# A change to a kernel

A Trainium2 kernel in Tile. Each change is traced through the code before it is run; then its result is given, and at the end why.

## The inputs

The reference program's inputs, by name, type and shape:

~~~text
x: float32 [16, 256, 256]
ctx_1024: float32 [16, 120, 256]
g_xattn: float32 [1]
g_ffn: float32 [1]
L0_xattn_pe: float32 [512, 64]
L0_xattn_W_in: float32 [256, 256]
L0_xattn_b_in: float32 [256]
L0_xattn_g_ln: float32 [256]
L0_xattn_beta_ln: float32 [256]
L0_xattn_Wp1: float32 [64, 320]
L0_xattn_bp1: float32 [320]
L0_xattn_Wp2: float32 [320, 256]
L0_xattn_bp2: float32 [256]
L0_xattn_a: float32 [1]
L0_xattn_g1: float32 [256]
L0_xattn_be1: float32 [256]
L0_xattn_W1a: float32 [256, 512]
L0_xattn_b1a: float32 [512]
L0_xattn_W1b: float32 [512, 256]
L0_xattn_b1b: float32 [256]
L0_xattn_g2: float32 [256]
L0_xattn_be2: float32 [256]
L0_xattn_W2a: float32 [256, 512]
L0_xattn_b2a: float32 [512]
L0_xattn_W2b: float32 [512, 256]
L0_xattn_b2b: float32 [256]
L0_ffn_Wm: float32 [256, 256]
L0_ffn_bm: float32 [256]
L0_ffn_expert_emb: float32 [32, 16]
L0_ffn_W1: float32 [16, 32, 128]
L0_ffn_b1: float32 [16, 128]
L0_ffn_W2: float32 [16, 128, 32]
L0_ffn_b2: float32 [16, 32]
L0_ffn_Wo: float32 [256, 256]
L0_ffn_bo: float32 [256]
~~~

## The kernel

This version passes the check below.

~~~python
from contextlib import ExitStack
from functools import partial
from itertools import chain
import concourse.bass as bass
import concourse.tile as tile
from concourse import mybir
from concourse.masks import make_identity
from concourse._compat import with_exitstack
FP = mybir.dt.float32
FR = mybir.dt.float32r
I32 = mybir.dt.int32
AF = mybir.ActivationFunctionType
ALU = mybir.AluOpType
AX = mybir.AxisListType
PSUM = bass.MemoryType.PSUM
DRAM = bass.MemoryType.DRAM
P = 128
B, L, D = 16, 256, 256
S = 120
SH = S // 2
LF = 512
DPOS = 64
DP1 = DPOS + D
DFF = 2 * D
NM = DFF // P
H, HD, E, I = 8, 32, 16, 128
NT = B * L // P
NB = 8
TB = 512
EPS = 1e-5
PW = 320
CH = 8
NK = D // CH
KST = 3 * HD + 2
GE = 2
AHEAD = 3
LOG2E = 1.4426950408889634
MAGIC = 1.5 * 2**23 + 127
EXP2 = (-0.00132646, 0.00967162, -0.05550735, 0.2402224, -0.69314698)
NH = 4
N1 = 4
BY_SCALAR = 8, 0, 0
FINISH = 8 * 3 * D
ROUTE = 8 * P + 12 * TB + 7 * TB + 4 * P
MLP = 8 * P + 24 * TB + 12 * NM * D
IDLE = 2 * TB
PARTS = 1, 1, 1
HALVES = ("turn", "first", "turn", "first"), ("conv", "second", "conv", "second")
SHARES = ("gpsimd", 0, 3), ("vector", 3, 2), ("vector", 5, 3)
AT = 5, 7
RATE = 2
LATE = 0
SPARSE = 2
LAG = 2
LOAD = E + 2
LASTS = 20, 20
SWITCH = 20, 16
COLS, at = {}, 0
for name, n in (
    ("bp1", 3), ("bp2", 2), ("g1", 2), ("be1", 2), ("b1a", 4), ("g2", 2), ("be2", 2), ("b2a", 4),
    ("bm", 2), ("b2", 16), ("a", 1), ("g_xattn", 1), ("g_ffn", 1),
):
    COLS[name] = at
    at += n
NCOL = at
ROWS_Z = {n: i * D for i, n in enumerate(("b_in", "g_ln", "beta_ln"))}
ROWS = {n: i * D for i, n in enumerate(("b1b", "b2b", "bo"))}
NROW = 3 * D
@with_exitstack
def block_kernel(
    ctx: ExitStack, tc, x, ctx_t, pe_t, cols, rows_z, rows, W_in, Wp1, Wp2, W1a, W1b, W2a, W2b,
    Wm, emb, W1, b1, W2, Wo, out,
):
    nc = tc.nc
    dram = ctx.enter_context(tc.tile_pool(name="dram", bufs=1, space=DRAM))
    base = ctx.enter_context(tc.tile_pool(name="base", bufs=1))
    const = ctx.enter_context(tc.tile_pool(name="const", bufs=1))
    small = ctx.enter_context(tc.tile_pool(name="small", bufs=2))
    x_tiles = x.rearrange("(t p) d -> p t d", p=P)
    out_tiles = out.rearrange("(t p) d -> p t d", p=P)
    cv = const.tile([P, NCOL], FP, name="cv")
    ident = const.tile([P, P], FP, name="ident")
    rev = const.tile([P, E], FP, name="rev")
    Y = const.tile([P, NT, D], FP, name="Y")
    mv1 = const.tile([P, NT, 2], FP, name="mv1")
    mv2 = const.tile([P, NT, 2], FP, name="mv2")
    mv3 = const.tile([P, NT, 2], FP, name="mv3")
    def col(name, i=0, n=P):
        c = COLS[name] + i
        return cv[0:n, c : c + 1]
    def scalar(name, func):
        t = const.tile([P, 1], FP, name=f"s_{name}")
        nc.scalar.activation(t, col(name), func)
        return t
    def split(hi, lo, src, scale, eng=None):
        eng = eng or nc.vector
        eng.tensor_scalar(hi, src, scale, None, ALU.mult)
        nc.vector.scalar_tensor_tensor(lo, src, scale, hi.bitcast(FP), ALU.mult, ALU.subtract)
    def rsqrt_eps(name, v, n, parts=P, twice=False, pool=small):
        m = 2 * n if twice else n
        ve, r, t = (
            pool.tile([P, m], FP, name=f"{name}_{k}", tag=f"{name}_{k}", bufs=2)[0:parts]
            for k in ("ve", "r", "t")
        )
        nc.vector.tensor_scalar(ve[:, 0:n], v, EPS, None, ALU.add)
        if twice:
            nc.vector.tensor_scalar(ve[:, n:], v, 1 + EPS, EPS * EPS, ALU.mult, ALU.add)
        nc.vector.tensor_scalar(
            t.bitcast(I32), ve.bitcast(I32), 1, None, ALU.arith_shift_right
        )
        nc.vector.tensor_scalar(
            r.bitcast(I32), t.bitcast(I32), -1.0, float(0x5F3759DF), ALU.mult, ALU.add
        )
        for _ in range(3):
            nc.vector.scalar_tensor_tensor(t, r, -0.5, r, ALU.mult, ALU.mult)
            nc.vector.tensor_tensor(t, t, ve, ALU.mult)
            nc.vector.scalar_tensor_tensor(r, t, 1.5, r, ALU.add, ALU.mult)
        return r
    def stats(mv, i, src, parts=P):
        st = small.tile([P, 6], FP, name="bn", tag="bn", bufs=4)[0:parts]
        nc.vector.bn_stats(st, src)
        nc.vector.bn_aggr(mv[0:parts, i, :], st)
    def normed(dst, src, mv, t0, r, by_scalar):
        mean = mv[:, t0 : t0 + 4, 0]
        if by_scalar:
            off = small.tile([P, 4], FP, name="off", tag="off", bufs=4)
            nc.vector.scalar_tensor_tensor(off, mean, -1.0, r, ALU.mult, ALU.mult)
        for j in range(4):
            c = slice(j, j + 1)
            if by_scalar:
                nc.scalar.activation(
                    dst[:, j, :], src[:, j, :], AF.Identity, bias=off[:, c], scale=r[:, c]
                )
            else:
                nc.vector.tensor_scalar(
                    dst[:, j, :], src[:, j, :], mean[:, c], r[:, c], ALU.subtract, ALU.mult
                )
    def parted(dst, src, row, n):
        for j in range(0, 4, 4 // n):
            k = slice(j, j + 4 // n)
            nc.gpsimd.tensor_tensor(
                dst[:, k, :], src[:, k, :], row.unsqueeze(1).to_broadcast([P, 4 // n, D]), ALU.add
            )
    def three(out, pairs):
        n = len(pairs)
        for i, ((l_hi, l_lo), (r_hi, r_lo)) in enumerate(pairs):
            for j, (l, r) in enumerate(((l_hi, r_hi), (l_hi, r_lo), (l_lo, r_hi))):
                nc.tensor.matmul(
                    out=out, lhsT=l, rhs=r, start=(i == 0 and j == 0),
                    stop=(i == n - 1 and j == 2),
                )
    def shift_through(ps, w, be, b, dst):
        for m in range(NM):
            for k in range(2):
                nc.tensor.matmul(
                    out=ps[:, m : m + 1], lhsT=w[:, k, bass.ts(m, P)], rhs=col(be, k),
                    start=(k == 0), stop=(k == 1),
                )
            yield
        c = COLS[b]
        nc.vector.tensor_tensor(dst, ps[:, 0:NM], cv[:, c : c + NM], ALU.add)
    def pair(pool, name, shape, bufs=1):
        return tuple(
            pool.tile(shape, FR, name=f"{name}_{k}", tag=f"{name}_{k}", bufs=bufs)
            for k in ("hi", "lo")
        )
    places = [None]
    def turn(job, bank):
        places.append(places.pop(0))
        job.nt = places[0] or pair(base, "nt", [P, 2, TB])
        for k in range(2):
            ps = bank("turn")
            for j in range(4):
                nc.tensor.transpose(ps[:, bass.ts(j, P)], job.n[:, j, bass.ts(k, P)], ident)
            hi, lo = (t[:, k] for t in job.nt)
            nc.scalar.copy(hi, ps)
            nc.vector.tensor_tensor(lo, ps, hi.bitcast(FP), ALU.subtract)
            yield 4 * P
    def project(ps, job, w, m):
        hi, lo = job.nt
        c = bass.ts(m, P)
        three(ps, [((w[0][:, k, c], w[1][:, k, c]), (hi[:, k], lo[:, k])) for k in range(2)])
    behind = {}
    def first(job, bank, w, b, bh, by_table):
        job.s = []
        for m in range(NM):
            ps = bank("first")
            project(ps, job, w, m)
            hi, lo = pair(s_in[0], "s", [P, TB], s_in[1])
            job.s.append((hi, lo))
            f = base.tile([P, TB], FP, name="silu", tag="silu", bufs=2)
            if by_table:
                nc.scalar.activation(hi, ps, AF.Silu, bias=b[:, m : m + 1])
                behind["act"] = nc.scalar.activation(f, ps, AF.Silu, bias=b[:, m : m + 1])
            else:
                nc.scalar.activation(f, ps, AF.Tanh, bias=bh[:, m : m + 1], scale=0.5)
                nc.vector.tensor_scalar(f, f, 0.5, 0.5, ALU.mult, ALU.add)
                nc.vector.scalar_tensor_tensor(f, ps, b[:, m : m + 1], f, ALU.add, ALU.mult)
                nc.vector.tensor_copy(hi, f)
            eng = nc.vector if by_table and m >= NM // 2 else nc.gpsimd
            ins = eng.tensor_tensor(lo, f, hi.bitcast(FP), ALU.subtract)
            if eng is nc.gpsimd:
                behind["pool"] = ins
            yield 6 * TB
    def second(job, bank, v, done, wide):
        s = job.s
        def part(ps, j2, j, k, halves, whole):
            c = bass.ts(2 * j2 + j, P)
            for i, (l, r) in halves:
                nc.tensor.matmul(
                    out=ps[:, j, :], lhsT=s[k][l][:, c], rhs=v[r][:, k],
                    start=(k == 0 and i == 0 and not (whole and j)),
                    stop=(k == NM - 1 and i == 2 and not (whole and not j)),
                )
        halves = tuple(enumerate(((0, 0), (0, 1), (1, 0))))
        def two():
            return bank("second").rearrange("p (j d) -> p j d", j=2)
        if wide:
            both = [two(), two()]
            for k in range(NM):
                for h in (halves[:2], halves[2:]):
                    for j in range(4):
                        part(both[j // 2], j // 2, j % 2, k, h, True)
                if k < NM - 1:
                    yield
            for j2 in range(2):
                done(j2, both[j2])
            yield
            return
        for j2 in range(2):
            ps = two()
            for j in range(2):
                for k in range(NM):
                    part(ps, j2, j, k, halves, False)
                if j == 0:
                    yield 3 * NM * D
            done(j2, ps)
            yield 3 * NM * D
    class Mlp2:
        def __init__(self, i):
            self.i = i
        def norms(self):
            t0 = 4 * self.i
            for j in range(4):
                stats(mv2, t0 + j, Y[:, t0 + j, :])
            self.r = rsqrt_eps("r2", mv2[:, t0 : t0 + 4, 1], 4)
        def prep(self):
            t0 = 4 * self.i
            self.x = base.tile([P, 4, D], FP, name="xr", tag="xr")
            nc.sync.dma_start(self.x, x_tiles[:, t0 : t0 + 4, :])
            self.n = base.tile([P, 4, D], FP, name="n", tag="n")
            normed(self.n, Y[:, t0 : t0 + 4, :], mv2, t0, self.r, self.i < BY_SCALAR[1])
            nc.vector.scalar_tensor_tensor(
                self.x, Y[:, t0 : t0 + 4, :], tgx, self.x, ALU.mult, ALU.add
            )
            parted(self.x, self.x, tb2b, PARTS[0])
        def first(self, bank):
            return first(self, bank, w2, b2f, b2h, self.i < 2)
        def second(self, bank):
            t0 = 4 * self.i
            def done(j2, ps):
                y = Y[:, t0 + 2 * j2 : t0 + 2 * j2 + 2, :]
                nc.vector.scalar_tensor_tensor(
                    y, ps, tgx, self.x[:, 2 * j2 : 2 * j2 + 2, :], ALU.mult, ALU.add
                )
                for j in (t0 + 2 * j2, t0 + 2 * j2 + 1):
                    stats(mv3, j, Y[:, j, :])
            return second(self, bank, v2, done, self.i < 2)
    def exp(d, y, m, p):
        nc.vector.tensor_scalar(y, d, LOG2E, -126.0, ALU.mult, ALU.max)
        nc.vector.tensor_scalar(m, y, MAGIC, None, ALU.add)
        nc.vector.scalar_tensor_tensor(y, m, MAGIC, y, ALU.subtract, ALU.subtract)
        nc.vector.tensor_scalar(m.bitcast(I32), m.bitcast(I32), 23, None, ALU.logical_shift_left)
        nc.vector.tensor_scalar(p, y, EXP2[0], EXP2[1], ALU.mult, ALU.add)
        nc.vector.tensor_tensor(p, p, y, ALU.mult)
        for c in EXP2[2:]:
            nc.vector.scalar_tensor_tensor(p, p, c, y, ALU.add, ALU.mult)
        nc.vector.scalar_tensor_tensor(y, p, 1.0, m, ALU.add, ALU.mult)
    NG = 4 * H
    grp = [P, NG, E]
    g_d = {}
    class Route:
        def __init__(self, i):
            self.i = i
        def norms(self):
            t0 = 4 * self.i
            self.r = rsqrt_eps("r3", mv3[:, t0 : t0 + 4, 1], 4)
        def prep(self):
            t0 = 4 * self.i
            y = Y[:, t0 : t0 + 4, :]
            self.n = base.tile([P, 4, D], FP, name="n", tag="n")
            normed(self.n, y, mv3, t0, self.r, self.i < BY_SCALAR[2])
            parted(y, y, tbo, PARTS[2])
        def first(self, bank):
            self.t = pair(route, "t", [P, 2, TB])
            self.td = dram.tile([2, 2, HD, 4, TB], FP, name="t_d", tag="t_d", bufs=2)
            for q in range(2):
                hi, lo = (t[:, q] for t in self.t)
                ps = bank("first")
                project(ps, self, wm, q)
                nc.scalar.activation(hi, ps, AF.Identity, bias=col("bm", q))
                nc.vector.scalar_tensor_tensor(
                    lo, ps, col("bm", q), hi.bitcast(FP), ALU.add, ALU.subtract
                )
                for k, t in enumerate((hi, lo)):
                    nc.sync.dma_start(
                        self.td[q, k].rearrange("r h t -> h r t"), t.bitcast(FP)
                    )
                yield 6 * TB
        def second(self, bank):
            ps = bank("second")
            pairs = [((bd[0][:, q], bd[1][:, q]), tuple(t[:, q] for t in self.t)) for q in range(2)]
            three(ps, pairs)
            lgt = route.tile([P, TB], FP, name="gt", tag="gt")
            nc.scalar.copy(lgt, ps)
            lg = bank("turn")
            for j in range(4):
                nc.tensor.transpose(lg[:, bass.ts(j, P)], lgt[:, bass.ts(j, P)], ident)
            lg = lg.rearrange("p (j q n) -> p j q n", j=4, q=2)
            lg = lg.rearrange("p j q (g e) -> p (j q g) e", e=E)
            def t3(name):
                return route.tile(grp, FP, name=name, tag=name)
            def t2(name):
                return small.tile([P, NG], FP, name=name, tag=name)
            def wide(t):
                return t.unsqueeze(2).to_broadcast(grp)
            top = t2("top")
            nc.vector.tensor_reduce(top, lg, AX.X, ALU.max)
            d = t3("d")
            nc.vector.tensor_tensor(d, lg, wide(top), ALU.subtract)
            yield 7 * TB
            c, one = t3("c"), t3("one")
            ex = t3("ex")
            if self.i:
                exp(d, ex, c, one)
                yield
            else:
                nc.scalar.activation(ex, d, AF.Exp)
            revb = rev.unsqueeze(1).to_broadcast(grp)
            nc.vector.scalar_tensor_tensor(c, d, 0.0, revb, ALU.is_equal, ALU.mult)
            k1 = t2("k1")
            nc.vector.tensor_reduce(k1, c, AX.X, ALU.max)
            nc.vector.tensor_tensor(one, c, wide(k1), ALU.is_equal)
            yield
            nc.vector.scalar_tensor_tensor(d, one, -3e38, d, ALU.mult, ALU.add)
            nc.vector.tensor_reduce(top, d, AX.X, ALU.max)
            nc.vector.tensor_tensor(c, d, wide(top), ALU.is_equal)
            yield
            nc.vector.tensor_tensor(c, c, revb, ALU.mult)
            nc.vector.tensor_reduce(k1, c, AX.X, ALU.max)
            yield
            total = t2("total")
            nc.vector.tensor_reduce(total, ex, AX.X, ALU.add)
            rden = t2("rden")
            nc.vector.reciprocal(rden, total)
            nc.vector.tensor_tensor(d, c, wide(k1), ALU.is_equal)
            nc.gpsimd.tensor_tensor(one, one, d, ALU.add)
            nc.gpsimd.tensor_tensor(ex, ex, one, ALU.mult)
            nc.gpsimd.tensor_tensor(ex, ex, wide(rden), ALU.mult)
            self.ex = ex
            yield
            yield
        def last(self, bank):
            ex = self.ex
            ps = bank("turn")
            for j in range(4):
                nc.tensor.transpose(
                    ps[:, bass.ts(j, P)],
                    ex[:, 8 * j : 8 * j + 8, :].rearrange("p h e -> p (h e)"), ident,
                )
            gt = route.tile([P, TB], FP, name="gt", tag="gt")
            nc.vector.tensor_copy(gt, ps)
            gd = dram.tile([P, TB], FP, name="g_d", tag="g_d", bufs=2)
            nc.sync.dma_start(gd, gt)
            g_d[self.i] = gd
            yield 4 * P
    def some(gen, n=1):
        for _ in range(n):
            next(gen, None)
    def load_stacks(i, td):
        for q in range(2):
            t = stacks[(2 * i + q) % 3]
            for part, n in ((0, 2), (2 * HD, 1)):
                src = bass.AP(
                    tensor=td.tensor, offset=td.offset + 2 * q * HD * 4 * TB,
                    ap=[[4 * TB, n * HD], [1, 4 * TB]],
                )
                nc.sync.dma_start(
                    t[part : part + n * HD].rearrange("p h t -> p (h t)").bitcast(FP), src
                )
    with ExitStack() as ph:
        banks = {
            name: ph.enter_context(tc.tile_pool(name=f"b_{name}", bufs=2, space=PSUM))
            for name in ("turn", "first", "second", "conv")
        }
        def bank(name):
            return banks[name].tile([P, TB], FP, name=f"b_{name}", tag=f"b_{name}")
        early = ph.enter_context(tc.tile_pool(name="early", bufs=2, side="right"))
        s_in = early, NM + 2
        cst = ph.enter_context(ExitStack())
        conv_p = cst.enter_context(tc.tile_pool(name="conv_p", bufs=1, side="right"))
        front_st = ph.enter_context(ExitStack())
        front = front_st.enter_context(tc.tile_pool(name="front", bufs=1))
        zn = conv_p.tile([S, (D + 1) * B], FP, name="zn")
        w1 = tuple(early.tile([P, 2, DFF], FR, name=f"w1_{k}", bufs=1) for k in ("hi", "lo"))
        v1 = tuple(early.tile([P, NM, D], FR, name=f"v1_{k}", bufs=1) for k in ("hi", "lo"))
        filt_d = dram.tile([D, 2 * PW], FP, name="filt_d")
        xs, hankel = {}, {}
        bc = early.tile([P, NROW], FP, name="bc", bufs=1)
        def row(name):
            return bc[:, ROWS[name] : ROWS[name] + D]
        def load_x(i):
            xs[i] = early.tile([P, 4, D], FP, name="xb", tag="xb", bufs=3)
            queue = nc.gpsimd if 2 <= i <= N1 else nc.sync
            queue.dma_start(xs[i], x_tiles[:, 4 * i : 4 * i + 4, :])
        def hank_tile():
            return conv_p.tile([P, CH * L], FP, name="hk", tag="hk", bufs=NH)
        def load_hankel(n):
            t = hank_tile()[0:S].rearrange("p (c l) -> p c l", c=CH)
            for par in range(2):
                src = bass.AP(
                    tensor=filt_d.tensor,
                    offset=filt_d.offset + n * CH * 2 * PW + par * PW,
                    ap=[[1, SH], [2 * PW, CH], [1, L]],
                )
                nc.sync.dma_start(t[par * SH : (par + 1) * SH], src)
            hankel[n] = t
        def staged(src, k, n, queue):
            t = early.tile([P, 4 * D], FP, name="stage", tag="stage", bufs=2)
            t = t.rearrange("p (k n) -> p k n", n=n)[:, 0:k]
            queue.dma_start(t, src)
            return t
        f1, f2, *f3 = (hank_tile() for _ in range(NH))
        s1 = f1[:, 0 : 3 * LF].rearrange("p (m l) -> p m l", m=3)
        window = f1[:, 3 * LF :]
        pe_sb = f2[0:DPOS, 0:LF]
        wp1 = f2[0:DPOS, LF : LF + DP1]
        wp2 = f2[:, LF + DP1 : LF + DP1 + 3 * D].rearrange("p (m d) -> p m d", m=3)
        nc.sync.dma_start(cv, cols)
        nc.sync.dma_start(pe_sb, pe_t)
        nc.sync.dma_start(wp1, Wp1)
        nc.sync.dma_start(wp2[:, 0:2, :], Wp2[0 : 2 * P, :].rearrange("(c p) n -> p c n", p=P))
        nc.sync.dma_start(wp2[0:DPOS, 2, :], Wp2[2 * P : DP1, :])
        w_in = front.tile([P, 2, D], FP, name="w_in")
        nc.scalar.dma_start(w_in, W_in.rearrange("(c p) n -> p c n", p=P))
        ctx_r = ctx_t.rearrange("(c p) n -> p c n", p=P)
        ctx_sb = [
            t[:, 8 * S * g : 8 * S * (g + 1)].rearrange("p (c n) -> p c n", c=2)
            for t, g in ((f3[0], 0), (f3[0], 1), (f3[1], 0), (f3[1], 1))
        ]
        def load_ctx(g):
            nc.scalar.dma_start(ctx_sb[g], ctx_r[:, :, bass.ts(g, 4 * S)])
        load_ctx(0)
        bz = front.tile([P, 3 * D], FP, name="bz")
        nc.scalar.dma_start(bz, rows_z.partition_broadcast(P))
        load_x(0)
        for g in (1, 2, 3):
            load_ctx(g)
        w1a = staged(W1a.rearrange("(c p) n -> p c n", p=P), 2, DFF, nc.sync)
        nc.scalar.dma_start(bc, rows.partition_broadcast(P))
        w1b = staged(W1b.rearrange("(c p) n -> p c n", p=P), NM, D, nc.sync)
        load_x(1)
        for t, step, start in ((window, 1, 0), (rev, -1, E)):
            nc.gpsimd.iota(
                t, pattern=[[step, t.shape[1]]], base=start, channel_multiplier=0,
                allow_small_or_imprecise_dtypes=True,
            )
        make_identity(nc, ident)
        ones = front.tile([P, 8 * TB // P], FR, name="ones")
        nc.gpsimd.memset(ones.bitcast(FP), 1.0)
        nc.scalar.copy(ones, ones.bitcast(FP))
        unit = dram.tile([P, 8 * TB // P], FP, name="unit")
        nc.scalar.dma_start(unit, ones.bitcast(FP))
        pick = front.tile([2 * HD, S], FR, name="pick")
        nc.gpsimd.memset(pick.bitcast(FP), 0.0)
        for k in (0, HD):
            nc.gpsimd.memset(pick[k : k + 1].bitcast(FP), 1.0)
        nc.scalar.copy(pick, pick.bitcast(FP))
        b_in = front.tile([2 * HD, D], FR, name="b_in")
        nc.vector.tensor_copy(b_in, bz[0 : 2 * HD, 0:D])
        low = slice(HD, 2 * HD)
        nc.vector.tensor_tensor(b_in[low], bz[low, 0:D], b_in[low].bitcast(FP), ALU.subtract)
        nc.gpsimd.memset(zn[:, D * B :], 0.0)
        filt = front.tile([P, 2, 2, PW], FP, name="filt")
        nc.gpsimd.memset(filt, 0.0)
        ea = scalar("a", AF.Exp)
        tgx = scalar("g_xattn", AF.Tanh)
        tgf = scalar("g_ffn", AF.Tanh)
        nea = const.tile([P, 1], FP, name="nea")
        nc.vector.tensor_scalar(nea, ea, -1.0, None, ALU.mult)
        nc.scalar.activation(window, window, AF.Exp, scale=nea)
        for m, n in enumerate((P, P, DPOS)):
            ps = bank("second")
            nc.tensor.matmul(
                out=ps[0:n], lhsT=wp1[:, m * P : m * P + n], rhs=pe_sb, start=True, stop=True
            )
            nc.scalar.activation(s1[0:n, m, :], ps[0:n], AF.Silu, bias=col("bp1", m, n))
        for c in range(2):
            ps = bank("conv")
            for m, n in enumerate((P, P, DPOS)):
                nc.tensor.matmul(
                    out=ps, lhsT=wp2[0:n, m, bass.ts(c, P)], rhs=s1[0:n, m, :],
                    start=(m == 0), stop=(m == 2),
                )
            for par in range(2):
                nc.vector.scalar_tensor_tensor(
                    filt[:, c, par, SH - 1 + par : SH - 1 + par + LF // 2],
                    ps.rearrange("p (m r) -> p r m", r=2)[:, par, :],
                    col("bp2", c),
                    window.rearrange("p (m r) -> p r m", r=2)[:, par, :],
                    ALU.add, ALU.mult,
                )
            nc.sync.dma_start(
                filt_d[bass.ts(c, P), :], filt[:, c].rearrange("p r w -> p (r w)")
            )
        for n in range(NH):
            load_hankel(n)
        zn3 = zn[:, 0 : D * B].rearrange("s (d b) -> s b d", b=B)
        def zrow(name, n):
            o = ROWS_Z[name]
            return bz[0:S, o : o + D].unsqueeze(1).to_broadcast([S, n, D])
        class Context:
            def __init__(self, half):
                self.half = half
            def product(self):
                self.mv = front.tile([P, 8, 2], FP, name="mvz", tag="mvz", bufs=2)
                self.ps = []
                for t in range(4):
                    ps = bank(HALVES[self.half][t]).rearrange("p (j d) -> p j d", j=2)
                    self.ps.append(ps)
                    for j in range(2):
                        out = ps[0:S, j, :]
                        nc.tensor.matmul(out=out, lhsT=pick, rhs=b_in, start=True, stop=False)
                        for k in range(2):
                            nc.tensor.matmul(
                                out=out,
                                lhsT=ctx_sb[2 * self.half + t // 2][
                                    :, k, bass.ts(2 * (t % 2) + j, S)
                                ],
                                rhs=w_in[:, k, :], start=False, stop=(k == 1),
                            )
                    for j in range(2):
                        stats(self.mv, 2 * t + j, ps[0:S, j, :], S)
            def norm(self):
                mean, var = (self.mv[0:S, :, k] for k in range(2))
                rz = rsqrt_eps("rz", var, 8, S, pool=front)
                off = front.tile([P, 8], FP, name="offz", tag="offz", bufs=2)[0:S]
                nc.vector.scalar_tensor_tensor(off, mean, -1.0, rz, ALU.mult, ALU.mult)
                z = f3[self.half][0:S].rearrange("p (b d) -> p b d", d=D)
                for j in range(8):
                    c = slice(j, j + 1)
                    nc.scalar.activation(
                        z[:, j, :], self.ps[j // 2][0:S, j % 2, :], AF.Identity, bias=off[:, c],
                        scale=rz[:, c],
                    )
                for eng, j, n in SHARES:
                    eng = getattr(nc, eng)
                    part = z[:, j : j + n, :]
                    eng.tensor_tensor(part, part, zrow("g_ln", n), ALU.mult)
                    eng.tensor_tensor(
                        zn3[:, 8 * self.half + j : 8 * self.half + j + n, :], part,
                        zrow("beta_ln", n), ALU.add,
                    )
        done_k = 0
        done_b = 0
        class Mlp1:
            def __init__(self, i):
                self.i = i
            def norms(self):
                i = self.i
                if i + 1 < NB and i + 1 not in xs:
                    load_x(i + 1)
                self.x = xb = xs.pop(i)
                t0 = 4 * i
                for j in range(4):
                    stats(mv1, t0 + j, xb[:, j, :])
                var = mv1[:, t0 : t0 + 4, 1]
                self.r = rsqrt_eps("r1", var, 4, twice=True)
            def prep(self):
                i, t0, xb, both = self.i, 4 * self.i, self.x, self.r
                self.n = early.tile([P, 4, D], FP, name="n1", tag="n1")
                normed(self.n, xb, mv1, t0, both[:, 4:8], i >= BY_SCALAR[0])
                normed(xb, xb, mv1, t0, both[:, 0:4], True)
                parted(xb, xb, row("b1b"), PARTS[1])
            def first(self, bank):
                return first(self, bank, w1, b1f, None, True)
            def second(self, bank):
                def done(j2, ps):
                    nonlocal done_b
                    xb = self.x[:, 2 * j2 : 2 * j2 + 2, :]
                    t = 4 * self.i + 2 * j2
                    y = Y[:, t : t + 2, :]
                    d = done_k * CH
                    if d:
                        nc.vector.tensor_tensor(
                            xb[:, :, 0:d], ps[:, :, 0:d], xb[:, :, 0:d], ALU.add
                        )
                        nc.gpsimd.tensor_tensor(
                            y[:, :, 0:d], xb[:, :, 0:d], y[:, :, 0:d], ALU.mult
                        )
                    if d < D:
                        nc.vector.tensor_tensor(y[:, :, d:], ps[:, :, d:], xb[:, :, d:], ALU.add)
                    done_b += 1
                return second(self, bank, v1, done, True)
        y4 = Y.rearrange("p (b h) d -> p h b d", h=2)
        turned = {}
        def conv_mm(k):
            hk = hankel.pop(k)
            ps = bank("conv").rearrange("p (g l) -> p g l", g=2)
            for g in range(2):
                for c in range(4):
                    d = k * CH + 4 * g + c
                    nc.tensor.matmul(
                        out=ps[bass.ts(c, 2 * B), g, :], lhsT=zn[:, d * B : (d + 2) * B],
                        rhs=hk[:, 4 * g + c, :], start=True, stop=True,
                    )
            t = conv_p.tile([P, 2, L], FP, name="cvs", tag="cvs", bufs=2)
            nc.scalar.copy(t, ps)
            turned[k] = t
            if k + NH < NK:
                load_hankel(k + NH)
        def conv_turn(k):
            nonlocal done_k
            t = turned.pop(k)
            ps = bank("turn")
            for h in range(2):
                for g in range(2):
                    nc.tensor.transpose(
                        ps[:, bass.ts(2 * h + g, P)], t[:, g, bass.ts(h, P)], ident
                    )
            v = ps.rearrange("p (h d b) -> p h b d", h=2, d=CH)
            b = done_b
            for h in range(2):
                y = y4[:, h, :, bass.ts(k, CH)]
                if b:
                    nc.vector.tensor_tensor(y[:, 0:b], v[:, h, 0:b], y[:, 0:b], ALU.mult)
                if b < B:
                    nc.vector.tensor_copy(y[:, b:], v[:, h, b:B])
            done_k += 1
        def conv():
            for k in range(NK):
                conv_mm(k)
                if k:
                    conv_turn(k - 1)
                yield
            conv_turn(NK - 1)
            yield
        b1f, b2f, b2h = (const.tile([P, NM], FP, name=n) for n in ("b1f", "b2f", "b2h"))
        def folded(t, g, be, b, w, f):
            for _ in shift_through(bank("first"), t, be, b, f):
                yield
            for k in range(2):
                split(w[0][:, k], w[1][:, k], t[:, k], col(g, k))
        m0 = Mlp1(0)
        fold = folded(w1a, "g1", "be1", "b1a", w1, b1f)
        parts = Context(0), Context(1)
        m0.norms()
        m0.prep()
        parts[0].product()
        parts[0].norm()
        parts[1].product()
        _ = [0 for _ in turn(m0, bank)]
        some(fold, 9)
        parts[1].norm()
        nc.scalar.copy(v1[0], w1b)
        nc.gpsimd.tensor_tensor(v1[1], w1b, v1[0].bitcast(FP), ALU.subtract)
        for _ in m0.first(bank):
            pass
        tb2b = const.tile([P, D], FP, name="tb2b")
        nc.vector.tensor_scalar(tb2b, row("b2b"), tgx, None, ALU.mult)
        tbo = const.tile([P, D], FP, name="tbo")
        nc.vector.tensor_scalar(tbo, row("bo"), tgf, None, ALU.mult)
        front_st.close()
        late = ctx.enter_context(tc.tile_pool(name="late", bufs=1))
        w2 = pair(late, "w2", [P, 2, DFF])
        v2 = pair(late, "v2", [P, NM, D])
        def halves(parts, src):
            with tc.issue_after(behind["act"].ins):
                nc.scalar.copy(parts[0], src)
            with tc.issue_after(behind["pool"].ins):
                nc.gpsimd.tensor_tensor(parts[1], src, parts[0].bitcast(FP), ALU.subtract)
        def early_weights():
            t = staged(W2a.rearrange("(c p) n -> p c n", p=P), 2, DFF, nc.gpsimd)
            yield from folded(t, "g2", "be2", "b2a", w2, b2f)
            nc.vector.tensor_scalar(b2h, b2f, 0.5, None, ALU.mult)
            yield
            t = staged(W2b.rearrange("(c p) n -> p c n", p=P), NM, D, nc.gpsimd)
            halves(v2, t)
            yield
        def units(t):
            nc.sync.dma_start(
                t[3 * HD : KST].rearrange("p h t -> p (h t)").bitcast(FP),
                unit.rearrange("(r p) c -> r (p c)", r=2),
            )
        def late_weights():
            for t in stacks[:2]:
                units(t)
            t = staged(Wm.rearrange("(c p) n -> p c n", p=P), 2, D, nc.sync)
            halves(wm, t)
            t = early.tile([P, 4 * D], FP, name="stage", tag="stage", bufs=2)
            t = t.rearrange("p (q c) -> p q c", c=P)[:, 0:2]
            nc.gpsimd.memset(t, 0.0)
            for q in range(2):
                for g in range(4):
                    nc.sync.dma_start(t[bass.ts(g, HD), q, bass.ts(4 * q + g, E)], emb)
            halves(bd, t)
            yield
            for q in range(2):
                ee = slice(8 * q, 8 * q + 8)
                t = early.tile([P, 4 * D], FP, name="stage", tag="stage", bufs=2)
                t = t.rearrange("p (e i) -> p e i", i=I)[0:KST]
                for g in range(3):
                    nc.sync.dma_start(t[bass.ts(g, HD)], W1[ee].rearrange("e h i -> h e i"))
                for k in range(2):
                    nc.sync.dma_start(
                        t[3 * HD + k : 3 * HD + k + 1], b1[ee].unsqueeze(0)
                    )
                w = wst[0:KST, ee]
                low = slice(2 * HD, KST)
                top = slice(3 * HD, 3 * HD + 1)
                with tc.issue_after(behind["act"].ins):
                    nc.scalar.copy(w, t)
                yield
                with tc.issue_after(behind["pool"].ins):
                    nc.gpsimd.tensor_tensor(w[low], t[low], w[low].bitcast(FP), ALU.subtract)
                yield
                with tc.issue_after(behind["act"].ins):
                    nc.scalar.copy(w[top], t[top])
                yield
            t = staged(Wo.rearrange("(c p) n -> p c n", p=P), 2, D, nc.sync)
            halves(wo, t)
            nc.sync.dma_start(w2s, W2.rearrange("e i o -> i e o"))
            yield
        jobs = [m0] + [Mlp1(i) for i in range(1, NB)]
        route0, mlp20 = Route(0), Mlp2(0)
        for n, job in zip(AT, (mlp20, Mlp2(1))):
            jobs.insert(n, job)
        def routing():
            route0.norms()
            route0.prep()
            yield
            for k, gen in enumerate((turn(route0, bank), route0.first(bank), route0.second(bank))):
                for _ in gen:
                    yield
                if k == 1:
                    load_stacks(0, route0.td)
            for _ in route0.last(bank):
                yield
        side, weights, routed = conv(), early_weights(), None
        since, every = 0, 1
        def mixed(gen, n=9):
            nonlocal since
            for _ in range(n):
                if next(gen, gen) is gen:
                    break
                since += 1
                if since % every == 0:
                    some(side)
                some(weights)
                if routed is not None and since % RATE == 0:
                    some(routed)
        jobs[1].norms()
        jobs[1].prep()
        for n, job in enumerate(jobs):
            nxt = jobs[n + 1 : n + 3]
            soon = nxt[1] if len(nxt) > 1 else None
            here = isinstance(soon, Mlp1) or (isinstance(soon, Mlp2) and n >= N1)
            if here:
                soon.norms()
            ahead = nxt[0].first(bank) if nxt else iter(())
            rest = job.second(bank)
            mixed(rest, 1)
            if nxt:
                mixed(turn(nxt[0], bank))
            for gen in (rest, ahead, rest, ahead):
                mixed(gen, 1)
            mixed(rest)
            if n == N1 - 1:
                some(side, NK + 1)
                cst.close()
                late2 = ctx.enter_context(tc.tile_pool(name="late2", bufs=1))
                route = ctx.enter_context(tc.tile_pool(name="route", bufs=1))
                wm = pair(late2, "wm", [P, 2, D])
                bd = pair(late2, "bd", [P, 2, P])
                wst = late2.tile([P, E, I], FR, name="wst")
                wo = pair(late2, "wo", [P, 2, D])
                w2s = late2.tile([I, E, HD], FP, name="w2s")
                stacks = [late2.tile([P, 4, TB], FR, name=f"stack{k}") for k in range(3)]
                places.append(tuple(stacks[2][:, 2 * k : 2 * k + 2] for k in range(2)))
                side, every = late_weights(), SPARSE
            if soon:
                if not here:
                    soon.norms()
                soon.prep()
            mixed(ahead)
            if n == jobs.index(mlp20) + LATE:
                routed = routing()
        some(routed, 29)
        some(side, 19)
        places[:] = [None]
        units(stacks[2])
    with ExitStack() as ph:
        def open_banks(name):
            pools.pop("aux", None)
            n = 2 if name == "aux" else 1
            pools[name] = sums.enter_context(tc.tile_pool(name=name, bufs=n, space=PSUM))
        pools = {
            name: ph.enter_context(tc.tile_pool(name=name, bufs=2, space=PSUM))
            for name in ("hps", "eo")
        }
        sums = ph.enter_context(ExitStack())
        third = None
        open_banks("aux")
        exps = ph.enter_context(tc.tile_pool(name="exps", bufs=1, side="right"))
        s_in = exps, NM
        combs, gates = {}, {}
        def bank(name):
            pool = pools.get("aux", pools["eo"])
            return pool.tile([P, TB], FP, name="aux", tag="eo" if pool is pools["eo"] else "aux")
        def load_gates(n):
            per = 2 * E // GE
            i, q, e = n // per, n % per // (E // GE), n % (E // GE) * GE
            t = exps.tile([P, GE, TB], FP, name="gates", tag="gates", bufs=4)
            src = bass.AP(
                tensor=g_d[i].tensor, offset=g_d[i].offset + (4 * q * E + e) * TB,
                ap=[[E * TB, 4], [0, HD], [1, GE * TB]],
            )
            nc.sync.dma_start(t.rearrange("p e t -> p (e t)"), src)
            gates[n] = t
        last = None
        def in_order(first, *others):
            nonlocal last
            with ExitStack() as st:
                if last is not None:
                    st.enter_context(tc.issue_after(last.ins))
                last = first()
            with tc.high_priority():
                for f in others:
                    with tc.issue_after(last.ins):
                        last = f()
        def hidden(i, q, e, g2):
            st = stacks[(2 * i + q) % 3]
            nonlocal third
            name = "hps"
            if third is not None:
                if third % 3 == 0:
                    name = "third"
                third += 1
            ps = pools[name].tile([I, 2, TB], FP, name=name, tag=name)
            def product(g):
                return nc.tensor.matmul(
                    out=ps[:, g, :], lhsT=wst[0:KST, e, :], rhs=st[0:KST, 2 * g2 + g, :],
                    start=True, stop=True,
                )
            in_order(*(partial(product, g) for g in range(2)))
            t = exps.tile([I, 2, TB], FP, name="hid", tag="hid", bufs=6)
            nc.scalar.activation(t, ps, AF.Gelu)
            return t
        def combine(n, i, q, e, hid):
            gs = gates[n // GE][:, e % GE, :]
            if e % GE == GE - 1:
                gates.pop(n // GE)
            eo = pools["eo"].tile([P, TB], FP, name="eo", tag="eo")
            def product(g):
                return nc.tensor.matmul(
                    out=eo[bass.ts(g, HD)], lhsT=w2s[:, e, :], rhs=hid[g // 2][:, g % 2, :],
                    start=True, stop=True,
                )
            in_order(*(partial(product, g) for g in range(4)))
            if e == 0:
                combs[i, q] = exps.tile([P, TB], FP, name="comb", tag="comb", bufs=2)
            comb = combs[i, q]
            to = comb if e == 0 else exps.tile([P, TB], FP, name="part", tag="part", bufs=2)
            nc.vector.scalar_tensor_tensor(to, eo, col("b2", e), gs, ALU.add, ALU.mult)
            if e:
                nc.gpsimd.tensor_tensor(comb, comb, to, ALU.add)
            if e == E - 1:
                high, low = combs[i, q] = pair(exps, "split", [P, TB], 2)
                nc.vector.tensor_copy(high, comb)
                eng = nc.gpsimd if i + 1 < NB else nc.vector
                eng.tensor_tensor(low, comb, high.bitcast(FP), ALU.subtract)
        def finish(i):
            comb = [combs.pop((i, q)) for q in range(2)]
            for j2 in range(2):
                t0 = 4 * i + 2 * j2
                ps = bank("second").rearrange("p (j d) -> p j d", j=2)
                for j in range(2):
                    c = bass.ts(2 * j2 + j, P)
                    three(ps[:, j, :], [
                        (tuple(t[:, c] for t in comb[q]), (wo[0][:, q], wo[1][:, q]))
                        for q in range(2)
                    ])
                yy = Y[:, t0 : t0 + 2, :]
                nc.vector.scalar_tensor_tensor(yy, ps, tgf, yy, ALU.mult, ALU.add)
                nc.sync.dma_start(out_tiles[:, t0 : t0 + 2, :], yy)
                yield FINISH // 2
        def pieces(i):
            if i:
                yield from finish(i - 1)
            beside = iter(())
            if i + 1 < NB:
                job = routes[i + 1] = Route(i + 1)
                job.norms()
                job.prep()
                yield from turn(job, bank)
                yield from job.first(bank)
                gates_of = job.second(bank)
                yield next(gates_of)
                beside = chain(gates_of, job.last(bank))
            if i + 2 < NB:
                job = Mlp2(i + 2)
                job.norms()
                job.prep()
                for w in chain(turn(job, bank), job.first(bank), job.second(bank)):
                    yield w + (next(beside, None) or 0)
            for w in beside:
                yield w or IDLE
        routes = {0: route0}
        per = 2 * E
        steps = [(i, q, e) for i in range(NB) for q in range(2) for e in range(E)]
        for n in range(AHEAD):
            load_gates(n)
        hids = {n: [hidden(*steps[n], g2) for g2 in range(2)] for n in range(LAG)}
        for n, step in enumerate(steps):
            i, s = n // per, n % per
            if i < NB - 1 and s in (0, SWITCH[i == NB - 2]) and n:
                sums.close()
                third = None if s == 0 else 0
                open_banks("aux" if s == 0 else "third")
            if s == 0:
                todo, used = pieces(i), 0
                whole = FINISH * (i > 0)
                if i + 1 < NB:
                    whole += ROUTE + (MLP if i + 2 < NB else 4 * IDLE)
            more = n + LAG < len(steps)
            if more:
                hids[n + LAG] = [hidden(*steps[n + LAG], 0)]
            while used * LASTS[i >= NB - 2] < whole * (s + 1):
                w = next(todo, None)
                if w is None:
                    break
                used += w
            if s == LOAD and i + 1 < NB:
                load_stacks(i + 1, routes[i + 1].td)
            combine(n, *step, hids.pop(n))
            if more:
                hids[n + LAG].append(hidden(*steps[n + LAG], 1))
            if n % GE == GE - 1 and n // GE + AHEAD < len(steps) // GE:
                load_gates(n // GE + AHEAD)
        some(finish(NB - 1), 3)
def kernel(**inputs):
    import numpy as np
    import concourse.bacc as bacc
    from concourse.bass_utils import run_bass_kernel_spmd
    given = {k: np.asarray(v) for k, v in inputs.items()}
    xa = {k[len("L0_xattn_") :]: v for k, v in given.items() if k.startswith("L0_xattn_")}
    ff = {k[len("L0_ffn_") :]: v for k, v in given.items() if k.startswith("L0_ffn_")}
    cols = np.zeros((P, NCOL), np.float32)
    def put(name, v):
        v = v.reshape(-1, v.shape[-1]) if v.ndim > 1 else v.reshape(-1, min(P, v.shape[0]))
        cols[: v.shape[1], COLS[name] : COLS[name] + v.shape[0]] = v.T
    put("bp1", xa["bp1"][: 2 * P])
    cols[: DP1 - 2 * P, COLS["bp1"] + 2] = xa["bp1"][2 * P :]
    for name in ("bp2", "g1", "be1", "b1a", "g2", "be2", "b2a"):
        put(name, xa[name])
    put("bm", ff["bm"])
    put("b2", np.tile(ff["b2"], (1, P // HD)))
    rows_z = np.concatenate([xa[k] for k in ("b_in", "g_ln", "beta_ln")])
    rows = np.concatenate([xa["b1b"], xa["b2b"], ff["bo"]])
    for name, v in (("a", xa["a"]), ("g_xattn", given["g_xattn"]), ("g_ffn", given["g_ffn"])):
        cols[:, COLS[name]] = v
    order = [2 * (SH - 1 - p) + par for par in range(2) for p in range(SH)]
    args = {
        "x": given["x"].reshape(B * L, D),
        "ctx_t": given["ctx_1024"][:, order, :].transpose(2, 0, 1).reshape(D, B * S),
        "pe_t": xa["pe"].T,
        "cols": cols,
        "rows_z": rows_z,
        "rows": rows,
        **{k: xa[k] for k in ("W_in", "Wp1", "Wp2", "W1a", "W1b", "W2a", "W2b")},
        "Wm": ff["Wm"],
        "emb": ff["expert_emb"],
        "W1": ff["W1"],
        "b1": ff["b1"],
        "W2": ff["W2"],
        "Wo": ff["Wo"],
    }
    nc = bacc.Bacc("TRN2", target_bir_lowering=False, num_devices=1)
    arrays, aps = {}, []
    for name, a in args.items():
        a = np.ascontiguousarray(a)
        arrays[f"in_{name}"] = a
        aps.append(
            nc.dram_tensor(
                f"in_{name}", a.shape, mybir.dt.from_np(a.dtype), kind="ExternalInput"
            ).ap()
        )
    aps.append(nc.dram_tensor("out_0", (B * L, D), FP, kind="ExternalOutput").ap())
    with tile.TileContext(nc, schedule_with_timeline_sim=True) as tc:
        block_kernel(tc, *aps)
    r = run_bass_kernel_spmd(nc, [arrays], core_ids=[0])
    return r.results[0]["out_0"].reshape(B, L, D)
~~~

## The check

Each version is built for the chip and then run in the instruction-level simulator with its race detector on. The run must end, and the outputs must be finite and agree with the reference within bounds. A version can fail by a data race, a semaphore race, a deadlock, NaN or inf, wrong values, a read of memory that it has not written, or a refusal by the build. The simulator fills memory that was never written with NaN and refuses most reads of bytes that still belong to an earlier tile. Tile gives a tile its slot at its first write; tiles of one tag take their slots in the order in which the code first writes them, while other ready work may be reordered; a deadlock over slots is found when the kernel is built. The race detector takes semaphore waits and drains, with what follows from them, as order. Queue order serves between TensorE's matmuls and transposes, except in the row-tile case below; on another engine it does not order a compute instruction's write after an earlier compute instruction's read, whatever the distance. It also counts as data races, when nothing orders them, two engines on one PSUM bank and 32-partition quadrant, reads included; two matmuls from different row tiles of one tiling mode into one bank and quadrant; and two Pool instructions in which different Q7 cores both read or both write the same 16 partitions, the cores being counted from each operand's start partition. A wait on an engine's compute instruction covers its earlier compute instructions. Most reads of SBUF or PSUM bytes last written under another tensor's name are refused, padding included.

## Change 1, to the kernel above

~~~diff
--- before.py
+++ after.py
@@ -48,9 +48,9 @@
 HALVES = ("turn", "first", "turn", "first"), ("conv", "second", "conv", "second")
 SHARES = ("gpsimd", 0, 3), ("vector", 3, 2), ("vector", 5, 3)
 AT = 5, 7
-RATE = 2
+RATE = 3
 LATE = 0
-SPARSE = 2
+SPARSE = 1
 LAG = 2
 LOAD = E + 2
 LASTS = 20, 20
~~~

### Trace

1. The diff has two hunks lines.
 - `RATE` 2 to 3: how often `mixed` advances `routed`. It moves `route0`'s accesses to base tags "n" and "nt", `stacks`, PSUM tags "turn", "first", "second", the `route` tiles and `td`/`g_d`.
 - `SPARSE` 2 to 1: how often `side = late_weights()` advances. It moves writes of `wm`, `bd`, `wst`, `wo`, `w2s`, the unit rows of `stacks[:2]`, and tag "stage" (2 slots).
 No shape or size changes.

2. Counting `since`. Wide `second` yields 3+1 = 4 times, `turn` 2, `first` 4, so each iteration with a successor counts 10. The jobs are m0, Mlp1(1..4), mlp20 at 5, Mlp1(5), Mlp2(1) at 7, Mlp1(6), Mlp1(7). Iteration n covers 10n+1 to 10n+10: rest at +1,+4,+6,+8, turn at +2,+3, ahead at +5,+7,+9,+10. The last covers 91 to 94.

3. `SPARSE`: `side, every = late_weights(), SPARSE` is reached at since 38. `late_weights` yields 1 + 2·3 + 1 = 8 times. Old calls fall at 40, 42, ..., 54; new ones at 39, 40, ..., 46. Before 38 `every` is 1 in both, so `conv()` and the `done_k`/`done_b` bookkeeping are unchanged.

4. Can "stage" be asked for while an older tile still has reads to come? Order: Wm, bd, q=0, q=1, Wo, on two slots. q=0 is allocated after `halves(wm, t)`; q=1 after the three q=0 pieces; Wo after q=1's last `nc.scalar.copy(w[top], t[top])`. Another user, `early_weights`, yields 4+1+1 times and is finished by since 6. Every slot wait is on earlier code, so no cycle.

5. Does `issue_after(behind["act"].ins)` point forwards? At 39 `next(gen)` runs first, so `behind` holds instructions of m=2 in jobs[4].first, or older. The "s" slots are 6; rest's four were last read at 38, before m=2 allocates. The edges point backwards; closed.

6. Pool core split: `w[low]`, `t[low]` start at partition 64, while `halves` starts at 0, so different cores can read the same stage bytes. Between the two readers of one slot lies a DMA refill that waits for the first reader, and the second reader waits for that refill. The Trainium skill's GPSIMD page asks for just such a wait between Pool instructions with different cores. For the readers of one stage slot, closed by the DMA chain.

7. `RATE`: `routed = routing()` is set at since 60. Old calls: 62, 64, 66, .... New calls: 63 norms+prep, 66 and 69 turn, 72 and 75 first, 78 `load_stacks` plus second's first piece, 81, 84, 87, 90, 93 the other five pieces. Second yields 6 times for i=0; the total is 12 with `last`.

8. Base "n" has one slot. Mlp2(1).n is written after 58 and read by turn at 62 and 63. `route0.prep` comes after the second turn half at 63; formerly it came between the halves. All readers now precede it. No later Mlp2 prep occurs in this phase.

9. Is `nt` overwritten before route0 has read it? `places` alternates: jobs[5] at 42 takes `stacks[2]`, jobs[6] at 52 base nt, jobs[7] at 62 `stacks[2]`, route0 at 66 base nt, jobs[8] at 72 `stacks[2]`, jobs[9] at 82 base nt. jobs[6].first ends at 60, before 66. jobs[7].first ends at 70, before 72. route0.first reads at 72 and 75, before 82. The slower rate could have broken this, but 7 counts remain.

10. Weights before use: `wm` and `bd` are written at 39; route0 reads them at 72 and 78. Outside `late_weights`, `wst`, `w2s`, `wo` are read only in the last phase, after `some(side, 19)`. `mv3` for rows 0..3 is filled by mlp20's `done` at 58, before 63.

11. PSUM "second", two slots: jobs[7].second holds both from 71 to 78. Route.second allocates after the `next(rest)` of 78, whose `done` calls have read both. jobs[8].second follows at 81. "turn" and "first" tiles are consumed within their own pieces. No tile is held over by the new rate.

12. Tail: after 93, eleven of the 12 pieces are done. `some(routed, 29)` runs `last`, setting `g_d[0]` before `load_gates(0)`. `load_stacks(0, ...)` at 78 writes stacks 0 and 1 in rows 0..95; unit rows were written at 39. `stacks[2]` is still `nt` for jobs[8], whose first ends at 80; `units(stacks[2])` comes after the loop. The `t3` tile `self.ex` lives on until `last`; Route(1) takes the `t3` tags only later.

13. Weighing: every moved allocation follows the last reader of its slot, and both generators are drained. The riskiest access is route0's `nt` across other turns; `places.append(places.pop(0))` with counts 75 < 82 closes it. What remains is unseen scheduler behaviour over slots. The forecast is a pass.

Verdict before the run: it passes the check (chance of passing: 94 in 100).

### Result

The version passed the check.

## Why change 1 passed

A near version deadlocked:

~~~text
DeadlockException: Deadlock detected!
Tile xr_4180 (needed by I-4181, InstDMACopy from kernel.py::250) is waiting for a slot of tag 'xr' (without tag= or offset=, a tile's tag is its name) of pool 'base' (bufs=1); all of that tag's slots are held by xr_3191.
Tile nt_hi_2717 (needed by I-2724, InstTensorCopy from kernel.py::176) is waiting for a slot of tag 'nt_hi' (without tag= or offset=, a tile's tag is its name) of pool 'base' (bufs=1); all of that tag's slots are held by nt_hi_2503.
If the tiles on a line above must be live at the same time, raise bufs= for their tag or give some of them another tag.
[cut]
~~~

From that version to this one:

~~~diff
--- before.py
+++ after.py
@@ -49,7 +49,7 @@
 SHARES = ("gpsimd", 0, 3), ("vector", 3, 2), ("vector", 5, 3)
 AT = 5, 7
-RATE = 5
+RATE = 3
 LATE = 0
-SPARSE = 2
+SPARSE = 1
 LAG = 2
 LOAD = E + 2
~~~

The rule comes from the message and the stated slot behaviour: a tile waits until the previous holder of its slot is released. Base tag "nt_hi" has one slot. `places.append(places.pop(0))` alternates turns: jobs[7] at count 62 takes `stacks[2]`, `route0` takes base "nt", jobs[8] at 72 takes `stacks[2]`, jobs[9] at 82 takes base "nt" again. If `route0.first` finishes reading before 82, the wait of jobs[9]'s turn for base "nt" is therefore on earlier code.

With `RATE = 3` the routing pieces run at 63 (prep), 66 and 69 (turn), 72 and 75 (first), so the last read is written 7 counts before 82.

With the near version's `RATE = 5` they run at 65, 70 and 75, 80 and 85. Jobs[9]'s turn at 82 asks for base "nt" while the second `project` of `route0` is still to come at 85. In that same count `next(gen)` first writes jobs[9].first's tile of PSUM tag "first", ahead of `route0`'s. That tile needs jobs[9]'s "nt", which waits for `route0`'s read, which waits its turn in "first". This matches the message's `nt_hi_2717` held by `nt_hi_2503`; the owners are likely, since the message names neither job. The "xr" line is likely a consequence. `SPARSE` also differs, but the kernel with `RATE = 2, SPARSE = 2` passes, and the "nt" schedule does not depend on it.

On a chip. No chip run of this version is shown, and a pass in the simulator leaves that open.

The trace in hindsight. Step 9 decided it, with the right counts: 75 for the last `route0` read, 82 for the next base "nt", 7 to spare. It also said that a slower rate could break this place, which the near run bears out. Step 1 is false in "The diff has two hunks lines": the diff has one hunk with two changed constants. Step 6 overstates the Trainium skill's GPSIMD page: that page asks for a wait where a Pool instruction reads partitions that a different core wrote in the preceding one, not between two readers; the order over the DMA refill that the step relies on stands without it. The other counts hold on recount: eight `late_weights` yields at 39 to 46, twelve routing pieces with eleven done by 93, `second` of jobs[7] at 71, 74, 76 and 78. The pass settles the doubt left in step 13 over how the scheduler places slots for this version; no step rests on omitted lines.

To carry over. When a change alters how often an interleaved generator advances, count its last read of each single-slot tile against the next allocation of that tag by the other jobs, and check whether both also share an ordered PSUM tag.
